# A change to a kernel

A Trainium2 kernel in raw Bass. Each change is traced through the code before it is run; then its result is given, and at the end why.

## The inputs

From the reference program:

~~~python
kernel_name = 'mk_sandwich_d1_jaxref_r8_bd52fb'
_drawn_inputs = setup_inputs
def setup_inputs(seed: int=0):
    np.random.seed(seed)
    _w = jnp.asarray
    def _L0_attn_setup():
        import jax, jax.numpy as jnp
        import numpy as np
        B, S, E, H = (2, 256, 256, 16)
        NOPE, ROPE, VD = (128, 64, 128)
        QH = NOPE + ROPE
        LORA = 64
        ROPE_THETA = 10000.0
        EPS = 1e-06
        def _rope(xp, cos, sin):
            d2 = xp.shape[-1] // 2
            x1, x2 = (xp[..., :d2], xp[..., d2:])
            return jnp.concatenate([x1 * cos - x2 * sin, x2 * cos + x1 * sin], axis=-1)
        key = jax.random.key(seed)
        ks = jax.random.split(key, 5)
        sd = lambda n: 1.0 / np.sqrt(n)
        return {'x': jax.random.normal(ks[0], (B, S, E), jnp.float32), 'wq': jax.random.normal(ks[1], (E, H * QH), jnp.float32) * sd(E), 'wkv_a': jax.random.normal(ks[2], (E, LORA + ROPE), jnp.float32) * sd(E), 'wkv_b': jax.random.normal(ks[3], (LORA, H * (NOPE + VD)), jnp.float32) * sd(LORA), 'wo': jax.random.normal(ks[4], (H * VD, E), jnp.float32) * sd(H * VD), 'kv_norm_scale': jnp.ones((LORA,), jnp.float32)}
    _L0_attn_in = _L0_attn_setup()
    def _L0_ffn_setup():
        import jax, jax.numpy as jnp
        import numpy as np
        B, S, H = (1, 128, 256)
        F = 128
        E = 16
        K = 2
        NS = 1
        ROUTE_SCALE = 1.0
        key = jax.random.key(seed)
        ks = jax.random.split(key, 8)
        def w(k, shape, fan_in):
            return jax.random.normal(k, shape, jnp.float32) * fan_in ** (-0.5)
        return {'hidden_states': jax.random.normal(ks[0], (B, S, H), jnp.float32), 'gate_w': w(ks[1], (H, E), H), 'expert_bias': jnp.zeros((E,), jnp.float32), 'shared_gate_w': w(ks[2], (H, F * NS), H), 'shared_up_w': w(ks[3], (H, F * NS), H), 'shared_down_w': w(ks[4], (F * NS, H), F * NS), 'experts_gate_up': w(ks[5], (E, H, 2 * F), H), 'experts_down': w(ks[6], (E, F, H), F)}
    _L0_ffn_in = _L0_ffn_setup()
    _d = {'L0_attn_x': _L0_attn_in['x'], 'L0_attn_wq': _L0_attn_in['wq'], 'L0_attn_wkv_a': _L0_attn_in['wkv_a'], 'L0_attn_wkv_b': _L0_attn_in['wkv_b'], 'L0_attn_wo': _L0_attn_in['wo'], 'L0_attn_kv_norm_scale': _L0_attn_in['kv_norm_scale'], 'L0_ffn_gate_w': _L0_ffn_in['gate_w'], 'L0_ffn_expert_bias': _L0_ffn_in['expert_bias'], 'L0_ffn_shared_gate_w': _L0_ffn_in['shared_gate_w'], 'L0_ffn_shared_up_w': _L0_ffn_in['shared_up_w'], 'L0_ffn_shared_down_w': _L0_ffn_in['shared_down_w'], 'L0_ffn_experts_gate_up': _L0_ffn_in['experts_gate_up'], 'L0_ffn_experts_down': _L0_ffn_in['experts_down']}
    _x0 = _d['L0_attn_x']
    _d['L0_attn_x'] = jax.random.normal(jax.random.fold_in(jax.random.key(seed), 1), (1, 2048, 256), dtype=_x0.dtype)
    del _x0
    return _d
def setup_inputs(seed=0):
    import zlib
    import numpy as np
    out = dict(_drawn_inputs(seed))
    spreads = {'L0_attn_kv_norm_scale': (1.0, 0.2), 'L0_ffn_expert_bias': (0.0, 0.1)}
    factors = {}
    for name, (base, spread) in spreads.items():
        noise = np.random.default_rng([zlib.crc32(name.encode()), seed]).standard_normal(out[name].shape)
        drawn = base * np.exp(spread * noise) if base else spread * noise
        out[name] = jnp.asarray(drawn.astype(out[name].dtype))
    for name, factor in factors.items():
        out[name] = (out[name] * factor).astype(out[name].dtype)
    return out
~~~

## The kernel

This version passes the check below. Parts that the changes do not touch are left out, as marked.

~~~python
from contextlib import ExitStack
import concourse.bass as bass
from concourse import mybir
F32 = mybir.dt.float32
F16 = mybir.dt.float16
BF16 = mybir.dt.bfloat16
U32 = mybir.dt.uint32
ALU = mybir.AluOpType
ACT = mybir.ActivationFunctionType
AX = mybir.AxisListType
P = 128
S, E = 2048, 256
NT = S // P
KE = E // P
H, NOPE, ROPE, VD, LORA = 16, 128, 64, 128, 64
QH = NOPE + ROPE
DK = LORA + ROPE
NP = H // 2
CQ = 512
NC = S // CQ
TC = CQ // P
HG = 4
NG = H // HG
QB = 4 * NG
NE, F = 16, 128
NX = NE + 1
TOPK = 2
# ... lines 28 to 31 left out
LN_EPS, RMS_EPS = 1e-5, 1e-6
WS = 64.0
# ... lines 34 to 39 left out
C_ID, C_COS, C_SIN = 0, P, P + NT * ROPE // 2
# ... lines 41 to 46 left out
C_END = C_TILE + MT
C_TAB = C_END
def attention_moe(nc, x, wq, wkv_a, wkv_b, wo, kv_scale, gate_w, bias, sh_gate, sh_up, sh_down,
                  ex_gu, ex_down, c32_d, c16_d, out):
    with ExitStack() as ctx:
        def sb(name, shape, dt=F32):
            return ctx.enter_context(nc.sbuf_tensor(name, shape, dt))
        def sem(name):
            return ctx.enter_context(nc.semaphore(name))
        c32 = sb("c32", [P, C_END])
# ... lines 57 to 59 left out
        xnTh = sb("xnTh", [P, KE, S], F16)
        xnTl = sb("xnTl", [P, KE, S], F16)
        WQh = sb("WQh", [P, KE, H * DK], F16)
        WQl = sb("WQl", [P, KE, H * DK], F16)
# ... lines 64 to 71 left out
        st6 = sb("st6", [P, NT, 6])
        mv = sb("mv", [P, NT, 2])
        var = sb("var", [P, NT])
        std = sb("std", [P, NT])
        rstd = sb("rstd", [P, NT])
# ... lines 77 to 80 left out
        stg = sb("stg", [P, 2, 2, CQ], F16)
# ... lines 82 to 84 left out
        sig = sb("sig", [P, TC, NE])
        sgb = sb("sgb", [P, TC, NE])
# ... lines 87 to 101 left out
        B = sb("B", [P, 4096])
        C = sb("C", [P, 4096])
# ... lines 104 to 114 left out
        tails = [w[:, :, :].rearrange("p a b -> p (a b)")[:, 8 * 2 * CQ:].bitcast(F32) for w in (WEh, WEl)]
# ... lines 116 to 122 left out
        hl = B[:, 3712:3840].bitcast(F16).rearrange("p (r c) -> p r c", r=2)
        xgh = C[:, 0:256].bitcast(F16).rearrange("p (r k c) -> p r k c", r=2, k=KE)
        xgl = C[:, 256:512].bitcast(F16).rearrange("p (r k c) -> p r k c", r=2, k=KE)
# ... lines 126 to 141 stand in the diff
        Pacc = D[:, 0:2048].rearrange("p (r s q) -> p r s q", r=2, s=2)
        minus_m = D[:, 2048:4096].rearrange("p (r s q) -> p r s q", r=2, s=2)
        stage = xnTl[:, :, :].rearrange("p k s -> p (k s)").bitcast(F32)[:, 0:2 * RAW].rearrange("p (r c) -> p r c", r=2)
# ... lines 145 to 156 left out
        identb, mask_qk, mask_kq, negident, zerob, before, onesb = (c16[:, i * P:(i + 1) * P] for i in range(7))
# ... lines 158 to 161 left out
        ps = ctx.enter_context(nc.psum_tensor("ps", [P, 8, 512], F32))
        BK_X, BK_O, BK_M = 4, 6, 7
        in_const, in_wa, in_wq, in_wkvb, in_wo = map(sem, ("in_const", "in_wa", "in_wq", "in_wkvb", "in_wo"))
        in_x = [sem(f"in_x_{g}") for g in range(NC)]
        var_ready, std_ready = map(sem, ("var_ready", "std_ready"))
        xn_ready, xt_ready, xh_done, xl_done = map(sem, ("xn_ready", "xt_ready", "xh_done", "xl_done"))
        kva_ready, kva_done = map(sem, ("kva_ready", "kva_done"))
        kfin_ready, kt_ready, kh_done, kl_done = map(sem, ("kfin_ready", "kt_ready", "kh_done", "kl_done"))
        wt_ready, wt_done, wf_ready, wfh_done, wfl_done = map(sem, (
            "wt_ready", "wt_done", "wf_ready", "wfh_done", "wfl_done"))
        small_hi, small_lo, pe_hi, pe_lo = map(sem, ("small_hi", "small_lo", "pe_hi", "pe_lo"))
        dve_seq = sem("dve_seq")
        qb_ready, lat_hi, lat_lo, x_free, rot_done, rot_hi, rot_lo = map(sem, (
            "qb_ready", "lat_hi", "lat_lo", "x_free", "rot_done", "rot_hi", "rot_lo"))
        tab_in = [sem(f"tab_in_{g}") for g in range(NC)]
        q_moved = [sem(f"q_moved_{i}") for i in range(4)]
        mx_ready, mx_free, m_ready, primed, seeded = map(sem, (
            "mx_ready", "mx_free", "m_ready", "primed", "seeded"))
        wide_ready, wide_done = map(sem, ("wide_ready", "wide_done"))
        st_ready, exp_done, pv_done, sum_done, l_done, o_free = map(sem, (
            "st_ready", "exp_done", "pv_done", "sum_done", "l_done", "o_free"))
# ... lines 183 to 195 stand in the diff
        xg_in = [sem(f"xg_in_{r}") for r in range(XR)]
        res_out = [sem(f"res_out_{r}") for r in range(XR)]
        ex_ready, exh_done, exl_done, gu_ready, silu_done, h_ready, ht_ready, hh_done, hl_done, dn_done, yo_ready = map(
            sem, ("ex_ready", "exh_done", "exl_done", "gu_ready", "silu_done", "h_ready", "ht_ready", "hh_done",
# ... lines 200 to 204 left out
        def tiles_of(qc):
            return TC * (qc + 1)
        def units(qc):
            return 2 * tiles_of(qc)
        def units_by(slot, qc, nq):
            U, slots = units(nq), 3 * tiles_of(qc)
            return min(U, slot + min(slot, max(U - slots, 0)))
        def spread_slots(qc, p):
# ... lines 213 to 231 stand in the diff
            return 3 * tiles_of(qc) - 3
# ... lines 233 to 236 left out
        x_tiles = x.rearrange("b (t p) e -> p (b t) e", p=P)
# ... lines 238 to 253 left out
        def xn2_of(qc, w):
            return (xn3 if qc == NC - 1 else xnb)[w].bitcast(F16).rearrange("p (k t) -> p k t", k=KE)
# ... lines 256 to 263 left out
        def _(sp):
# ... lines 265 to 274 left out
            sp.dma_start(tab_c, rope_d[:, :, 0:CQ]).then_inc(tab_in[0], 16)
            sp.wait_ge(wf_ready, H)
            sp.dma_start(tab_d, rope_d[:, :, CQ:2 * CQ]).then_inc(tab_in[1], 16)
# ... lines 278 to 283 stand in the diff
            def move_rot(G, i):
                sp.wait_ge(rot_lo, 2 * G + i + 1)
                rows = slice(LORA + HR * i, LORA + HR * (i + 1))
                for s in range(HG):
# ... lines 288 to 293 stand in the diff
                        move_lat(G, i)
# ... lines 295 to 305 left out
            def rows_of(qc, lnt, x1):
                tiles = slice(qc * TC, (qc + 1) * TC)
                sp.wait_ge(xn2_ready, (qc + 1) * TC)
                sp.dma_start(xn2_tiles[:, tiles, :], lnt).then_inc(rows_out, 16)
                sp.dma_start(x1_tiles[:, tiles, :], x1).then_inc(rows_out, 16)
            for qc in range(NC):
# ... lines 312 to 320 left out
                for p in range(NP):
# ... lines 322 to 324 left out
                    if qc and p == 1:
                        rows_of(qc - 1, yb, xb)
# ... lines 327 to 344 stand in the diff
                sp.dma_start(xg[:, n % XR, :], xn2_tiles[:, n, :]).then_inc(row_in[n % XR], 16)
# ... lines 346 to 450 left out
        def _(act):
# ... lines 452 to 458 left out
            def copy(dst, src, scale=1.0):
                return nc.scalar.activation(dst, src, ACT.Copy, scale=scale)
# ... lines 461 to 497 left out
            def seed(qc, p, kt):
                if kt >= tiles_of(qc):
                    p, kt = p + 1, kt - tiles_of(qc)
                if kt == 0:
                    act.wait_ge(wide_done, 2 * (qc * NP + p) + 2)
                c0, bk = max(kt - TC * qc, 0) * P, 2 * (kt % ST_RING)
                act.wait_ge(exp_done, CR_EXP - ST_RING + first_kt(qc) + p * tiles_of(qc) + kt + 1)
# ... lines 505 to 512 stand in the diff
                    act.wait_ge(q_moved[slot - 2], moved(G, slot - 2))
# ... lines 514 to 524 stand in the diff
                copy(OT[:, bass.ds(p * CQ, CQ)], ps[:, BK_O, :]).then_inc(o_free, 1)
            def scores_to_probs(qc, p):
# ... lines 527 to 530 left out
                for kt in range(KT):
# ... lines 532 to 534 left out
                    act.wait_ge(pv_done, n + 1)
# ... lines 536 to 541 stand in the diff
                        values_out(qc, p - 1)
# ... lines 543 to 573 stand in the diff
                for i in range(2):
                    if G < 2 * NG:
# ... lines 576 to 579 left out
            for qc in range(NC):
                if qc == NC - 1:
                    act.wait_ge(shared_in, 80)
                    copy(WEh[:, NE, :], stage[:, 0, :], WS).then_inc(raw_hi, 1)
# ... lines 584 to 596 stand in the diff
                def turned(j):
# ... lines 598 to 603 left out
                    act.wait_ge(rows_out, 32 * qc)
# ... lines 605 to 620 stand in the diff
                copy(xgh[:, r], ps[:, r, 0:E].rearrange("p (k c) -> p k c", k=KE)).then_inc(exh_done, 1)
# ... lines 622 to 648 left out
            for k in range(GT, GT + 3):
# ... lines 650 to 656 stand in the diff
                    t, acc = g * TC + j, parts_of(g, 0)[:, j]
                    ins = nc.scalar.activation(acc, acc, ACT.Identity, bias=shiftb[:, t:t + 1], scale=rstd[:, t:t + 1])
# ... lines 659 to 662 left out
        def _(dve):
            steps = [0]
            def link(ins):
                steps[0] += 1
                ins.then_inc(dve_seq, 1)
                dve.wait_ge(dve_seq, steps[0])
# ... lines 669 to 686 left out
            roots = [0]
            def inv_std(n, eps, scale=1.0, src=None, first=0):
                src = mv[:, first:n, 1] if src is None else src
# ... lines 690 to 738 left out
            for g in range(H):
# ... lines 740 to 751 left out
                if g == PE_AFTER:
                    dve.wait_ge(pe_hi, 4)
                    for k in range(KE):
                        for x in range(2):
                            V.scalar_tensor_tensor(
                                out=rope_cols(WQl, k, x), in0=rope_raw(k, x), scalar=WS, in1=rope_cols(WQh, k, x),
                                op0=ALU.mult, op1=ALU.subtract).then_inc(pe_lo, 1)
            dve.wait_ge(wf_ready, H)
# ... lines 760 to 767 stand in the diff
                if G >= 2:
                    dve.wait_ge(rot_lo, 2 * G - 2)
                dve.wait_ge(qb_ready, 4 * G + 3)
                V.tensor_tensor(q[:, 0], ps[:, 2, :], tab[:, 0], ALU.mult)
                V.tensor_tensor(q[:, 2], ps[:, 2, :], tab[:, 1], ALU.mult).then_inc(x_free, 1)
                dve.wait_ge(qb_ready, 4 * G + 4)
# ... lines 774 to 801 stand in the diff
                s, i4, kc = j // (U // 2), j % (U // 2) // (qc + 1), j % (qc + 1)
                w = CQ if kc < qc else P * (i4 + 1)
# ... lines 804 to 815 left out
            def pair(qc, p):
# ... lines 817 to 821 left out
                for slot in range(3 * KT + 1):
# ... lines 823 to 826 left out
                    if ahead:
                        for s in range(2):
                            if slot == spreads[s]:
# ... lines 830 to 844 stand in the diff
                dve.wait_ge(sum_done, CR_SUM + first_kt(qc) + (p + 1) * tiles_of(qc))
                V.tensor_reduce(Lp[:, bass.ds(2 * p, 2), :],
                                Pacc[:, p % 2].rearrange("p s (b c) -> p s b c", c=32),
                                AX.X, ALU.add, apply_transpose=True).then_inc(l_done, 1)
# ... lines 849 to 853 left out
            def layer_norm(src, dst, done=None, first=0, n=TC):
                moments(src, n, first)
                inv_std(n, LN_EPS, first=first)
                for j in range(first, n):
                    ins = V.tensor_scalar(dst[:, j, :], src[:, j, :], mv[:, j, 0:1], rstd[:, j:j + 1],
                                          ALU.subtract, ALU.mult)
                if done is None:
# ... lines 861 to 912 stand in the diff
            def normalised(qc, j):
                for b in range(2):
# ... lines 915 to 917 left out
                    V.tensor_tensor(On_of(qc)[:, j % 2, 512 * b:512 * b + 512].rearrange("p (h c) -> p h c", c=LORA),
# ... lines 919 to 931 stand in the diff
                                ALU.subtract).then_inc(x2l_done, 1)
            def choose(qc, part):
                tiles = slice(qc * TC, (qc + 1) * TC)
                if part == 0:
                    dve.wait_ge(sig_ready, qc + 1)
                    link(V.tensor_tensor(sgb[:, :, :], sig[:, :, :],
                                         biasb[:, :].unsqueeze(1).broadcast_to([P, TC, NE]), ALU.add))
                if part == 1:
                    for j in range(TC):
                        ins = V.max(top8[:, j, :], sgb[:, j, :])
                    link(ins)
                if part == 2:
                    for j in range(TC):
                        ins = V.max_index(idx8[:, j, :], top8[:, j, :], sgb[:, j, :])
                    link(ins)
                    link(V.tensor_copy(idxf[:, :, :], idx8[:, :, :]))
                if part == 3:
                    iota4 = iota.unsqueeze(1).broadcast_to([P, TC, NE])
                    for k in range(TOPK):
                        ins = V.tensor_tensor(pick[:, k, tiles, :], iota4,
                                              idxf[:, :, k:k + 1].broadcast_to([P, TC, NE]), ALU.is_equal)
                    link(ins)
                    V.tensor_tensor(pickb[:, :, :], pick[:, 0, tiles, :], pick[:, 1, tiles, :],
                                    ALU.add).then_inc(pickb_ready, 1)
            def shares(qc, part):
                tiles = slice(qc * TC, (qc + 1) * TC)
                if part == 0:
                    for k in range(TOPK):
                        ins = V.tensor_tensor(scr_p[:, k], pick[:, k, tiles, :], sig[:, :, :], ALU.mult)
                    link(ins)
                    for k in range(TOPK):
                        ins = V.tensor_reduce(share[:, tiles, k], scr_p[:, k], AX.X, ALU.add)
                    link(ins)
                if part == 1:
                    link(V.tensor_tensor(rsum[:, 0, :], share[:, tiles, 0], share[:, tiles, 1], ALU.add))
                    link(V.tensor_scalar(rsum[:, 0, :], rsum[:, 0, :], 1e-20, None, ALU.add))
                    link(V.reciprocal(rsum[:, 1, :], rsum[:, 0, :]))
                    link(V.tensor_tensor(share[:, tiles, :], share[:, tiles, :],
# ... lines 970 to 982 stand in the diff
                                             ALU.add))
                if part == 2:
# ... lines 985 to 1007 left out
            for qc in range(NC):
                if qc == NC - 1:
# ... lines 1010 to 1039 stand in the diff
            which, col = scr[:, 1536:1536 + MT], scr[:, 1600:1600 + MT]
# ... lines 1041 to 1156 left out
        def _(pe):
            T = nc.tensor
            def three(dst, ah, al, bh, bl, first=True, last=True):
                T.matmul(dst, ah, bh, start=first, stop=False)
                T.matmul(dst, ah, bl, start=False, stop=False)
                return T.matmul(dst, al, bh, start=False, stop=last)
# ... lines 1163 to 1185 left out
            for h in range(H + 1):
# ... lines 1187 to 1196 left out
                if h > 0:
# ... lines 1198 to 1207 left out
                    if g == KT_AFTER:
                        pe.wait_ge(kfin_ready, 1)
                        for t in range(NT):
                            ins = T.transpose(ps[:, t // TC, t % TC * P:(t % TC + 1) * P], kv[:, t, :], ident)
                            if t % TC == TC - 1:
# ... lines 1213 to 1219 stand in the diff
            def logits(qc, bank):
                pe.wait_ge(x2l_done, (qc + 1) * KE)
                for j in range(TC):
                    for k in range(KE):
                        tok = slice(j * P, (j + 1) * P)
# ... lines 1225 to 1227 left out
            def ranks(qc, bank):
                pe.wait_ge(pickb_ready, qc + 1)
                pk = pickb[:, :, :].rearrange("p t e -> p (t e)")
                T.matmul(ps[:, bank, 64:64 + TC * NE], before, pk, start=True, stop=True)
                T.matmul(ps[:, bank, 64 + TC * NE:64 + 2 * TC * NE], onesb, pk, start=True,
                         stop=True).then_inc(rank_ready, 1)
            def project(G, b, bank):
                tok = slice(G // NG * CQ, (G // NG + 1) * CQ)
                cols = slice((G % NG * 4 + b) * P, (G % NG * 4 + b + 1) * P)
                for k in range(KE):
# ... lines 1238 to 1244 stand in the diff
                for b in range(2 * ST_RING):
                    ins = T.matmul(ps[:, b, :], zerob, c16[:, 0:CQ], start=True, stop=True)
                ins.then_inc(primed, 1)
# ... lines 1248 to 1292 left out
            def pair(qc, p):
# ... lines 1294 to 1297 left out
                def between(slot):
                    if nq < NC and slot < 3 * KT:
                        for j in range(units_by(slot, qc, nq), units_by(slot + 1, qc, nq)):
                            max_unit(nq, np_, j)
# ... lines 1302 to 1338 stand in the diff
                    scores(qc, p, kt, 1)
# ... lines 1340 to 1365 left out
            for qc in range(NC):
# ... lines 1367 to 1397 left out
                turn_out(0)
# ... lines 1399 to 1404 stand in the diff
                    if j + 2 < TC:
# ... lines 1406 to 1525 left out
~~~

## The check

Each version is built for the chip and then run in the instruction-level simulator with its race detector on. The run must end, and the outputs must be finite and agree with the reference within bounds. A version can fail by a data race, a semaphore race, a deadlock, NaN or inf, wrong values, a read of memory that it has not written, or a refusal by the build. The simulator fills memory that was never written with NaN and refuses most reads of bytes that still belong to an earlier tile. The race detector takes semaphore waits and drains, with what follows from them, as order. Queue order serves between TensorE's matmuls and transposes, except in the row-tile case below; on another engine it does not order a compute instruction's write after an earlier compute instruction's read, whatever the distance. It also counts as data races, when nothing orders them, two engines on one PSUM bank and 32-partition quadrant, reads included; two matmuls from different row tiles of one tiling mode into one bank and quadrant; and two Pool instructions in which different Q7 cores both read or both write the same 16 partitions, the cores being counted from each operand's start partition. A wait on an engine's compute instruction covers its earlier compute instructions. Most reads of SBUF or PSUM bytes last written under another tensor's name are refused, padding included.

## Change 1, to the kernel above

~~~diff
--- before.py
+++ after.py
@@ -126,16 +126,15 @@
         scr = C[:, 1024:4096]
         mapf = D[:, 0:2 * P].rearrange("p (k c) -> p k c", k=2)
         sel_t = D[:, 512:512 + 2 * MT].rearrange("p (k m) -> p k m", k=2)
-        xr3, ysb3, lnt3, x13 = (B[:, i * TC * E:(i + 1) * TC * E].rearrange("p (t e) -> p t e", t=TC) for i in range(4))
+        ysb3, x13 = (B[:, i * TC * E:(i + 1) * TC * E].rearrange("p (t e) -> p t e", t=TC) for i in range(2))
         xn3 = [D[:, i * CQ:(i + 1) * CQ] for i in range(2)]
         yb, xb = (t[:, 0:TC * E].rearrange("p (t e) -> p t e", t=TC) for t in tails)
         xnb = [t[:, TC * E:TC * E + CQ] for t in tails]
-        ra, rc = (t[:, TC * E + CQ:TC * E + 2 * CQ] for t in tails)
-        rb = c32[:, C_COS + 2 * CQ:C_COS + 3 * CQ]
+        ra, rc = (t[:, TC * E + CQ:TC * E + CQ + CQ // 2] for t in tails)
         tab_c = c32[:, C_COS:C_COS + 2 * CQ].rearrange("p (w q) -> p w q", w=2)
         tab_d = D[:, 0:2 * CQ].rearrange("p (w q) -> p w q", w=2)
         first_rot = B[:, :].rearrange("p (r i q) -> p r i q", r=2, i=4)
-        first_stg = C[:, 0:2048].bitcast(F16).rearrange("p (r w q) -> p r w q", r=4, w=2)
+        first_stg = C[:, :].bitcast(F16).rearrange("p (r w q) -> p r w q", r=8, w=2)
         wkvb_raw = C[:, :].rearrange("p (h c) -> p h c", h=H)
         OT = C[:, :]
         wo_raw = D[:, 0:4096].rearrange("p (h e) -> p h e", h=H)
@@ -183,13 +182,13 @@
         raw_gu_in = [sem(f"raw_gu_in_{r}") for r in range(2)]
         raw_dn_in = [sem(f"raw_dn_in_{r}") for r in range(2)]
         shared_in, raw_hi, raw_lo = map(sem, ("shared_in", "raw_hi", "raw_lo"))
-        den_read = sem("den_read")
+        den_read, log_out = sem("den_read"), sem("log_out")
         den_ready, t1_ready, on_ready, t2_ready, ont_ready, mo_ready, ysb_ready = map(sem, (
             "den_ready", "t1_ready", "on_ready", "t2_ready", "ont_ready", "mo_ready", "ysb_ready"))
         xr_in, xn2_ready, xt2_ready, x2h_done, x2l_done = map(sem, (
             "xr_in", "xn2_ready", "xt2_ready", "x2h_done", "x2l_done"))
-        log_ready, sig_ready, pickb_ready, rank_ready, rank_read, where_ready = map(sem, (
-            "log_ready", "sig_ready", "pickb_ready", "rank_ready", "rank_read", "where_ready"))
+        log_ready, sig_ready, pickb_ready, rank_ready, where_ready = map(sem, (
+            "log_ready", "sig_ready", "pickb_ready", "rank_ready", "where_ready"))
         map_zero, map_in, map_back, rows_out = map(sem, ("map_zero", "map_in", "map_back", "rows_out"))
         sel_ready, tok_ready, tok_done, res_ready = map(sem, ("sel_ready", "tok_ready", "tok_done", "res_ready"))
         row_in = [sem(f"row_in_{r}") for r in range(XR)]
@@ -213,19 +212,22 @@
             nq = qc + (p == NP - 1)
             first = units(nq) // 2 + 3 - (nq > qc == 0) * 2
             if Q_IN_LOOP(qc):
-                first = max(first, 13)
+                first = max(first, 15)
             return first, min(units(nq) + 2, 3 * tiles_of(qc))
+        def sum_slot(qc, p):
+            return min(units(qc + (p == NP - 1) if qc < NC - 1 else qc) + 3, 3 * tiles_of(qc) - 1)
         def Q_IN_LOOP(qc):
             return qc in (1, 2)
         HR = ROPE // 2
         def moved(G, slot):
-            return (G + 1) * (32 if slot < 2 else 64)
+            early, later = min(G + 1, 2 * NG), max(G + 1 - 2 * NG, 0)
+            return early * (16 if slot < 2 else 64) + later * (32 if slot < 2 else 128)
         def qt(qc, h, w):
             if qc % 2:
                 return QT_A[:, h, w]
             return QT_W[h // 8][:, h % 8, w]
         def stage_of(G, slot):
-            return first_stg[:, slot] if G < 2 * NG else stg[:, slot % 2]
+            return first_stg[:, G % 2 * 4 + slot] if G < 2 * NG else stg[:, slot % 2]
         def table_of(qc):
             return tab_d if qc == 1 else tab_c
         def late(qc):
@@ -278,6 +280,8 @@
             def move_lat(G, i):
                 sp.wait_ge(lat_lo, 2 * G + i + 1)
                 for s in range(2):
+                    if s == 0 and G < 2 * NG:
+                        continue
                     h = G % NG * HG + 2 * i + s
                     sp.dma_start(qt(G // NG, h, slice(0, 2))[0:LORA],
                                  stage_of(G, i)[LORA * s:LORA * (s + 1)]).then_inc(q_moved[i], 16)
@@ -288,6 +292,15 @@
                     h = G % NG * HG + s
                     sp.dma_start(qt(G // NG, h, slice(0, 2))[rows],
                                  stage_of(G, 2 + i)[HR * s:HR * (s + 1)]).then_inc(q_moved[2 + i], 16)
+            def move_half(G, i):
+                sp.wait_ge(rot_lo, 2 * G + i + 1)
+                for x in range(2):
+                    rows = slice(LORA + HR * x, LORA + HR * (x + 1))
+                    for s in range(HG):
+                        h = G % NG * HG + s
+                        st = stage_of(G, 2 + i)[HR * s:HR * (s + 1)].rearrange("p w (x q) -> p w x q", x=2)
+                        sp.dma_start(qt(G // NG, h, slice(0, 2))[rows][:, :, i * CQ // 2:(i + 1) * CQ // 2],
+                                     st[:, :, x]).then_inc(q_moved[2 + i], 16)
             for G in range(2 * NG + 1):
                 for i in range(2):
                     if G < 2 * NG:
@@ -327,18 +340,18 @@
                     if Q_IN_LOOP(qc):
                         G = (qc + 1) * NG + p // 2
                         for i in range(2):
-                            (move_rot if p % 2 else move_lat)(G, i)
+                            (move_half if p % 2 else move_lat)(G, i)
                     if qc < NC - 1 and p == NP - 2:
                         if qc:
                             sp.wait_ge(rows_out, 32 * qc)
                         sp.dma_start(xb, x_tiles[:, qc * TC:(qc + 1) * TC, :]).then_inc(xr_in, 16)
                     if qc == 1 and p == NP - 1:
-                        sp.wait_ge(x_free, 2 * 3 * NG)
+                        sp.wait_ge(rot_lo, 2 * 3 * NG)
                         sp.dma_start(tab_c, rope_d[:, :, 3 * CQ:4 * CQ]).then_inc(tab_in[3], 16)
             sp.wait_ge(pv_done, CR_PV + first_kt(NC))
             sp.wait_ge(sum_done, CR_SUM + first_kt(NC))
-            sp.dma_start(xr3, x_tiles[:, (NC - 1) * TC:NC * TC, :]).then_inc(xr_in, 16)
-            rows_of(NC - 1, lnt3, x13)
+            sp.dma_start(x13, x_tiles[:, (NC - 1) * TC:NC * TC, :]).then_inc(xr_in, 16)
+            rows_of(NC - 1, ysb3, x13)
             def load_own(n):
                 if n >= XR:
                     sp.wait_ge(ex_ready, n - XR + 1)
@@ -505,8 +518,8 @@
                 copy(ps[:, bk:bk + 2, c0:], minus_m[:, p % 2, :, c0:]).then_inc(seeded, 1)
             def stage_free(G, slot):
                 if G < 2 * NG:
-                    if G:
-                        act.wait_ge(q_moved[slot], moved(G - 1, slot))
+                    if G > 1:
+                        act.wait_ge(q_moved[slot], moved(G - 2, slot))
                 elif slot < 2:
                     act.wait_ge(q_moved[slot + 2], moved(G - 1, slot + 2))
                 else:
@@ -514,11 +527,15 @@
             def lat_high(G, i, bank):
                 act.wait_ge(qb_ready, 4 * G + i + 1)
                 stage_free(G, i)
-                copy(stage_of(G, i)[:, 0], ps[:, bank, :], 1 / WS).then_inc(lat_hi, 1)
+                if G < 2 * NG:
+                    copy(qt(G // NG, G % NG * HG + 2 * i, 0)[0:LORA], ps[0:LORA, bank, :], 1 / WS)
+                    copy(stage_of(G, i)[LORA:, 0], ps[LORA:, bank, :], 1 / WS).then_inc(lat_hi, 1)
+                else:
+                    copy(stage_of(G, i)[:, 0], ps[:, bank, :], 1 / WS).then_inc(lat_hi, 1)
             def rot_high(G, i):
                 act.wait_ge(rot_done, 2 * G + i + 1)
                 stage_free(G, 2 + i)
-                src = first_rot[:, G % 2, 2 * i] if G < 2 * NG else (ra, rc)[i]
+                src = first_rot[:, G % 2, 2 * i] if G < 2 * NG else ps[:, BK_M, :]
                 copy(stage_of(G, 2 + i)[:, 0], src).then_inc(rot_hi, 1)
             def values_out(qc, p):
                 act.wait_ge(pv_done, CR_PV + first_kt(qc) + (p + 1) * tiles_of(qc))
@@ -536,6 +553,8 @@
                     act.wait_ge(sum_done, n + 1)
                     nc.scalar.activation(Pr[:, kt % P_RING, :, c0:], ps[:, 2 * (kt % ST_RING):2 * (kt % ST_RING) + 2, c0:],
                                          ACT.Exp, scale=SM_SCALE).then_inc(exp_done, 1)
+                    if Q_IN_LOOP(qc) and p % 2 and kt in (1, 3):
+                        rot_high(G, kt // 2)
                     if p < NP - 1 or kt < KT - ST_RING:
                         seed(qc, p, kt + ST_RING)
                     if kt == LAG - 1 and p:
@@ -543,31 +562,28 @@
                     if qc == NC - 1 and kt in cuts:
                         cut_expert(p, cuts.index(kt))
                     if Q_IN_LOOP(qc):
-                        if p % 2 == 0 and kt in (0, 2):
-                            lat_high(G, kt // 2, BK_M)
-                        if p % 2 and kt in (3, 4):
-                            rot_high(G, kt - 3)
-                    if qc and (p, kt) in ((0, 2), (0, 6)):
-                        act.wait_ge(var_ready, 2 + 2 * (qc - 1) + (kt == 6) + 1)
-                        nc.scalar.activation(std[:, 0:TC], var[:, 0:TC], ACT.Sqrt).then_inc(std_ready, 1)
+                        if p % 2 == 0 and kt in (0, 3):
+                            lat_high(G, kt // 3, BK_M)
                     if qc and p in (2, 3) and kt == KT - 1:
                         xn2_high(qc - 1, p - 2, BK_M)
                     if qc and p == 4 and kt == KT - 1:
-                        sigmoids(qc - 1, BK_M)
+                        logits_out(qc - 1, BK_M)
             def cut_expert(p, r):
                 act.wait_ge(raw_gu_in[1 - r], (p + 1) * 16)
                 act.wait_ge(raw_dn_in[1 - r], (p + 1) * 16)
                 copy(WEh[:, 2 * p + r, :], stage[:, 1 - r, :], WS).then_inc(raw_hi, 1)
-            def root(j, r):
-                act.wait_ge(var_ready, 2 + 2 * (NC - 1) + 2 * j + r + 1)
+            def root(qc, j, r):
+                act.wait_ge(var_ready, 2 + (qc * TC + j) * 2 + r + 1)
                 nc.scalar.activation(std[:, j:j + 1], var[:, j:j + 1], ACT.Sqrt).then_inc(std_ready, 1)
             def xn2_high(qc, k, bank):
                 act.wait_ge(xt2_ready, qc * KE + k + 1)
                 copy(xn2_of(qc, 0)[:, k, :], ps[:, bank, :]).then_inc(x2h_done, 1)
-            def sigmoids(qc, bank):
+            def logits_out(qc, bank):
                 act.wait_ge(log_ready, qc + 1)
-                nc.scalar.activation(sig[:, :, :].rearrange("p t e -> p (t e)"), ps[:, bank, 0:TC * NE],
-                                     ACT.Sigmoid, scale=1 / WS).then_inc(sig_ready, 1)
+                copy(sgb[:, :, :].rearrange("p t e -> p (t e)"), ps[:, bank, 0:TC * NE], 1 / WS).then_inc(log_out, 1)
+            def sigmoids(qc):
+                act.wait_ge(log_out, qc + 1)
+                nc.scalar.activation(sig[:, :, :], sgb[:, :, :], ACT.Sigmoid).then_inc(sig_ready, 1)
             act.wait_ge(pe_lo, 4)
             act.wait_ge(wfl_done, H)
             for G in range(2 * NG + 1):
@@ -584,13 +600,17 @@
                 act.wait_ge(primed, qc + 1)
                 for kt in range(ST_RING):
                     seed(qc, 0, kt)
-                if qc == 0:
+                if qc:
+                    root(qc - 1, TC - 1, 1)
+                else:
                     for i in range(4):
                         act.wait_ge(q_moved[i], moved(2 * NG - 1, i))
                 for p in range(NP):
                     if qc == NC - 1 and p == NP // 2:
                         act.wait_ge(rows_out, 32 * qc)
                     scores_to_probs(qc, p)
+                if qc:
+                    sigmoids(qc - 1)
                 values_out(qc, NP - 1)
                 act.wait_ge(sum_done, CR_SUM + first_kt(qc + 1))
                 OnT = OnT_of(qc)
@@ -605,16 +625,16 @@
                 for j in range(TC):
                     if j + 1 < TC:
                         turned(j + 1)
-                    if qc == NC - 1 and j:
-                        root(j - 1, 1)
+                    if j:
+                        root(qc, j - 1, 1)
                     act.wait_ge(mo_ready, qc * TC + j + 1)
                     copy((ysb3 if qc == NC - 1 else yb)[:, j, :], ps[:, j % 2, 0:E]).then_inc(ysb_ready, 1)
-                    if qc == NC - 1:
-                        root(j, 0)
-            root(TC - 1, 1)
+                    root(qc, j, 0)
+            root(NC - 1, TC - 1, 1)
             for k in range(KE):
                 xn2_high(NC - 1, k, 4 + k)
-            sigmoids(NC - 1, 6)
+            logits_out(NC - 1, 6)
+            sigmoids(NC - 1)
             def x_high(n, r):
                 act.wait_ge(ex_ready, n + 1)
                 act.wait_ge(gu_ready, n + 1)
@@ -650,7 +670,7 @@
                 step(k, k % XR, GT // XR, k)
             def last_norm(k, g, first, n):
                 tiles = slice(g * TC + first, g * TC + n)
-                act.wait_ge(var_ready, 2 + 2 * (NC - 1) + 2 * TC + k + 1)
+                act.wait_ge(var_ready, 2 + 2 * NT + k + 1)
                 nc.scalar.activation(std[:, tiles], var[:, tiles], ACT.Sqrt).then_inc(std_ready, 1)
                 act.wait_ge(shift_ready, k + 1)
                 for j in range(first, n):
@@ -760,8 +780,15 @@
             def lat_low(G, i, bank):
                 dve.wait_ge(lat_hi, 2 * G + i + 1)
                 st = stage_of(G, i)
-                V.scalar_tensor_tensor(out=st[:, 1], in0=ps[:, bank, :], scalar=1 / WS, in1=st[:, 0],
-                                       op0=ALU.mult, op1=ALU.subtract).then_inc(lat_lo, 1)
+                if G < 2 * NG:
+                    q = qt(G // NG, G % NG * HG + 2 * i, slice(0, 2))
+                    V.scalar_tensor_tensor(out=q[0:LORA, 1], in0=ps[0:LORA, bank, :], scalar=1 / WS,
+                                           in1=q[0:LORA, 0], op0=ALU.mult, op1=ALU.subtract)
+                    V.scalar_tensor_tensor(out=st[LORA:, 1], in0=ps[LORA:, bank, :], scalar=1 / WS, in1=st[LORA:, 0],
+                                           op0=ALU.mult, op1=ALU.subtract).then_inc(lat_lo, 1)
+                else:
+                    V.scalar_tensor_tensor(out=st[:, 1], in0=ps[:, bank, :], scalar=1 / WS, in1=st[:, 0],
+                                           op0=ALU.mult, op1=ALU.subtract).then_inc(lat_lo, 1)
             def first_turns(G):
                 tab, q = table_of(G // NG), first_rot[:, G % 2]
                 dve.wait_ge(tab_in[G // NG], 16)
@@ -774,28 +801,25 @@
                 V.tensor_tensor(q[:, 1], ps[:, 3, :], tab[:, 1], ALU.mult)
                 V.tensor_tensor(q[:, 3], ps[:, 3, :], tab[:, 0], ALU.mult).then_inc(x_free, 1)
             def turns(G, slot):
+                i, part = (slot - 3) // 7, (slot - 3) % 7
+                half = slice(i * CQ // 2, (i + 1) * CQ // 2)
                 tab = table_of(G // NG)
-                if slot == 3:
-                    dve.wait_ge(tab_in[G // NG], 16)
-                    dve.wait_ge(qb_ready, 4 * G + 3)
-                    V.tensor_tensor(ra, ps[:, BK_M, :], tab[:, 0], ALU.mult)
-                    V.tensor_tensor(rc, ps[:, BK_M, :], tab[:, 1], ALU.mult).then_inc(x_free, 1)
-                if slot == 8:
-                    dve.wait_ge(x_free, 2 * G + 1)
-                    dve.wait_ge(qb_ready, 4 * G + 4)
-                    link(V.tensor_tensor(rb, ps[:, BK_M, :], tab[:, 1], ALU.mult))
-                if slot == 9:
-                    V.tensor_tensor(ra, ra, rb, ALU.subtract).then_inc(rot_done, 1)
-                    dve.wait_ge(rot_done, 2 * G + 1)
-                    V.tensor_tensor(rb, ps[:, BK_M, :], tab[:, 0], ALU.mult).then_inc(x_free, 1)
-                if slot == 10:
-                    dve.wait_ge(x_free, 2 * G + 2)
-                    V.tensor_tensor(rc, rc, rb, ALU.add).then_inc(rot_done, 1)
-                if slot in (15, 17):
-                    i = (slot - 15) // 2
+                one, two = ps[:, BK_M, 0:CQ // 2], ps[:, BK_M, CQ // 2:]
+                if part == 0 and i < 2:
+                    if i == 0:
+                        dve.wait_ge(tab_in[G // NG], 16)
+                    dve.wait_ge(qb_ready, 4 * G + 3 + i)
+                    V.tensor_tensor(ra, one, tab[:, 0, half], ALU.mult)
+                    link(V.tensor_tensor(rc, one, tab[:, 1, half], ALU.mult))
+                    link(V.tensor_tensor(one, two, tab[:, 1, half], ALU.mult))
+                if part == 1 and i < 2:
+                    V.tensor_tensor(one, ra, one, ALU.subtract)
+                    link(V.tensor_tensor(two, two, tab[:, 0, half], ALU.mult))
+                    V.tensor_tensor(two, rc, two, ALU.add).then_inc(rot_done, 1)
+                if part == 4 and i < 2:
                     st = stage_of(G, 2 + i)
                     dve.wait_ge(rot_hi, 2 * G + i + 1)
-                    V.tensor_tensor(st[:, 1], (ra, rc)[i], st[:, 0], ALU.subtract).then_inc(rot_lo, 1)
+                    V.tensor_tensor(st[:, 1], ps[:, BK_M, :], st[:, 0], ALU.subtract).then_inc(rot_lo, 1)
             def maxima(qc, p, j):
                 U = units(qc)
                 n0 = first_unit(qc) + p * U
@@ -830,15 +854,15 @@
                                 widen(nq, np_, s)
                     if slot == 3 * KT:
                         continue
-                    if slot == units(qc) // 4 + 1 and p:
+                    if slot == sum_slot(qc, p) and p:
                         part_sums(qc, p - 1)
                     if Q_IN_LOOP(qc):
-                        if p % 2 == 0 and slot in (5, 12):
-                            lat_low(G, slot // 12, BK_M)
-                        if p % 2:
+                        if p % 2 == 0 and slot in (5, 13):
+                            lat_low(G, slot // 13, BK_M)
+                        if p % 2 and slot >= 3:
                             turns(G, slot)
-                    if qc:
-                        block_norm(qc - 1, p, slot)
+                    if qc and p in (3, 4) and slot == 0:
+                        xn2_low(qc - 1, p - 3, BK_M)
                     if qc == NC - 1 and slot % 3 == 2 and kt in (KT - 6, KT - 3):
                         cut_expert(p, int(kt == KT - 3))
             def part_sums(qc, p):
@@ -861,52 +885,6 @@
                     link(ins)
                 else:
                     ins.then_inc(done, 1)
-            def aggregate():
-                for j in range(TC):
-                    ins = V.bn_aggr(mv[:, j, :], st6[:, j, :])
-                link(ins)
-                V.tensor_scalar(var[:, 0:TC], mv[:, 0:TC, 1], 1.0, LN_EPS, ALU.mult, ALU.add).then_inc(var_ready, 1)
-            def inverted():
-                roots[0] += 1
-                dve.wait_ge(std_ready, roots[0])
-                link(V.reciprocal(rstd[:, 0:TC], std[:, 0:TC]))
-            def block_norm(qc, p, slot):
-                if p == 0:
-                    if slot < TC:
-                        dve.wait_ge(ysb_ready, qc * TC + slot + 1)
-                        ins = V.bn_stats(st6[:, slot, :], yb[:, slot, :])
-                        if slot == TC - 1:
-                            link(ins)
-                    if slot == TC:
-                        aggregate()
-                    if slot == 11:
-                        inverted()
-                        dve.wait_ge(xr_in, 16 * (qc + 1))
-                    if 13 <= slot < 13 + TC:
-                        j = slot - 13
-                        link(V.tensor_scalar(yb[:, j, :], yb[:, j, :], mv[:, j, 0:1], rstd[:, j:j + 1],
-                                             ALU.subtract, ALU.mult))
-                        link(V.tensor_tensor(xb[:, j, :], xb[:, j, :], yb[:, j, :], ALU.add))
-                        ins = V.bn_stats(st6[:, j, :], xb[:, j, :])
-                        if j == TC - 1:
-                            link(ins)
-                    if slot == 13 + TC:
-                        aggregate()
-                if p == 1:
-                    if slot == 0:
-                        inverted()
-                    if 0 < slot <= TC:
-                        j = slot - 1
-                        V.tensor_scalar(yb[:, j, :], xb[:, j, :], mv[:, j, 0:1], rstd[:, j:j + 1],
-                                        ALU.subtract, ALU.mult).then_inc(xn2_ready, 1)
-                if p in (3, 4) and slot == 0:
-                    xn2_low(qc, p - 3, BK_M)
-                if p == 5 and slot in (1, 2, 3, 4):
-                    choose(qc, slot - 1)
-                if p == 6 and slot in (0, 1, 2, 3):
-                    places(qc, slot, BK_M)
-                if p == 6 and slot in (5, 6):
-                    shares(qc, slot - 5)
             scr_p = scr_r[:, 0:128].rearrange("p (k t e) -> p k t e", k=TOPK, t=TC)
             scr_c = scr_r[:, 128:192].rearrange("p (t e) -> p t e", t=TC)
             scr_s = scr_r[:, 192:208]
@@ -919,13 +897,15 @@
                                     ps[:, 4 + b, :].rearrange("p (h c) -> p h c", c=LORA),
                                     rL[:, 8 * b:8 * b + 8, j:j + 1].broadcast_to([P, 8, LORA]),
                                     ALU.mult).then_inc(on_ready, 1)
-            def first_norm(j):
-                dve.wait_ge(ysb_ready, (NC - 1) * TC + j + 1)
-                layer_norm(ysb3, lnt3, first=j, n=j + 1)
-                dve.wait_ge(xr_in, 16 * NC)
-                link(V.tensor_tensor(x13[:, j, :], xr3[:, j, :], lnt3[:, j, :], ALU.add))
-            def second_norm(j):
-                layer_norm(x13, lnt3, xn2_ready, first=j, n=j + 1)
+            def first_norm(qc, j):
+                y, x1 = (ysb3, x13) if qc == NC - 1 else (yb, xb)
+                dve.wait_ge(ysb_ready, qc * TC + j + 1)
+                layer_norm(y, y, first=j, n=j + 1)
+                dve.wait_ge(xr_in, 16 * (qc + 1))
+                link(V.tensor_tensor(x1[:, j, :], x1[:, j, :], y[:, j, :], ALU.add))
+            def second_norm(qc, j):
+                y, x1 = (ysb3, x13) if qc == NC - 1 else (yb, xb)
+                layer_norm(x1, y, xn2_ready, first=j, n=j + 1)
             def xn2_low(qc, k, bank):
                 dve.wait_ge(x2h_done, qc * KE + k + 1)
                 V.tensor_tensor(xn2_of(qc, 1)[:, k, :], ps[:, bank, :], xn2_of(qc, 0)[:, k, :],
@@ -970,13 +950,9 @@
                                          rsum[:, 1, :].unsqueeze(2).broadcast_to([P, TC, TOPK]), ALU.mult))
             def places(qc, part, bank):
                 tiles = slice(qc * TC, (qc + 1) * TC)
-                ranks = xn2_of(qc, 1)[:, 0, 0:4 * TC * NE].bitcast(F32)
-                rank = ranks.rearrange("p (w t e) -> p w t e", w=2, t=TC)
-                if part == 0:
+                rank = ps[:, bank, 64:64 + 2 * TC * NE].rearrange("p (w t e) -> p w t e", w=2, t=TC)
+                if part == 1:
                     dve.wait_ge(rank_ready, qc + 1)
-                    V.tensor_copy(ranks, ps[:, bank, 64:64 + 2 * TC * NE]).then_inc(rank_read, 1)
-                    dve.wait_ge(rank_read, qc + 1)
-                if part == 1:
                     for j in range(TC):
                         V.tensor_tensor(place[:, j, :], rank[:, 0, j, :], counts[:, j % 2, :], ALU.add)
                         link(V.tensor_tensor(counts[:, (j + 1) % 2, :], rank[:, 1, j, :], counts[:, j % 2, :],
@@ -1010,30 +986,39 @@
                     dve.wait_ge(raw_hi, 1)
                     V.scalar_tensor_tensor(out=WEl[:, NE, :], in0=stage[:, 0, :], scalar=WS, in1=WEh[:, NE, :],
                                            op0=ALU.mult, op1=ALU.subtract).then_inc(raw_lo, 1)
+                if qc:
+                    second_norm(qc - 1, TC - 1)
                 for p in range(NP):
                     if qc == NC - 1 and p == NP // 2:
                         dve.wait_ge(rows_out, 32 * qc)
                     pair(qc, p)
                 part_sums(qc, NP - 1)
+                if qc:
+                    for part in range(4):
+                        choose(qc - 1, part)
                 dve.wait_ge(pv_done, CR_PV + first_kt(qc + 1))
                 dve.wait_ge(den_ready, qc + 1)
                 V.reciprocal(rL[:, :, :].rearrange("p h j -> p (h j)"), ps[:, BK_M, 0:H * TC]).then_inc(den_read, 1)
                 dve.wait_ge(den_read, qc + 1)
                 normalised(qc, 0)
                 normalised(qc, 1)
+                if qc:
+                    for part in range(1, 4):
+                        places(qc - 1, part, 2)
+                    shares(qc - 1, 0)
+                    shares(qc - 1, 1)
                 for j in range(TC):
                     if j + 2 < TC:
                         normalised(qc, j + 2)
-                    if qc == NC - 1:
-                        first_norm(j)
-                        if j + 1 < TC:
-                            second_norm(j)
-            second_norm(TC - 1)
+                    first_norm(qc, j)
+                    if j + 1 < TC:
+                        second_norm(qc, j)
+            second_norm(NC - 1, TC - 1)
             for k in range(KE):
                 xn2_low(NC - 1, k, 4 + k)
             for part in range(4):
                 choose(NC - 1, part)
-            for part in range(4):
+            for part in range(1, 4):
                 places(NC - 1, part, 6)
             n_tiles, ends = scr[:, 256:256 + NE], [scr[:, 288 + 16 * i:304 + 16 * i] for i in range(2)]
             end = ends[(NE.bit_length() - 1) % 2]
@@ -1213,7 +1198,7 @@
                                 ins.then_inc(kt_ready, 1)
             def turn_xn2(qc, k, bank):
                 pe.wait_ge(xn2_ready, (qc + 1) * TC)
-                src = lnt3 if qc == NC - 1 else yb
+                src = ysb3 if qc == NC - 1 else yb
                 for j in range(TC):
                     ins = T.transpose(ps[:, bank, j * P:(j + 1) * P], src[:, j, k * P:(k + 1) * P], ident)
                 ins.then_inc(xt2_ready, 1)
@@ -1238,7 +1223,16 @@
                     ins = three(ps[:, bank, :], WQh[:, k, cols], WQl[:, k, cols], xnTh[:, k, tok], xnTl[:, k, tok],
                                 k == 0, k == KE - 1)
                 ins.then_inc(qb_ready, 1)
+            def project_half(G, i):
+                tok = slice(G // NG * CQ + i * CQ // 2, G // NG * CQ + (i + 1) * CQ // 2)
+                for x in range(2):
+                    cols = slice((G % NG * 4 + 2 + x) * P, (G % NG * 4 + 3 + x) * P)
+                    for k in range(KE):
+                        ins = three(ps[:, BK_M, x * CQ // 2:(x + 1) * CQ // 2], WQh[:, k, cols], WQl[:, k, cols],
+                                    xnTh[:, k, tok], xnTl[:, k, tok], k == 0, k == KE - 1)
+                ins.then_inc(qb_ready, 1)
             def group_in(G):
+                pe.wait_ge(lat_lo, 2 * G + 2)
                 for i in range(4):
                     pe.wait_ge(q_moved[i], moved(G, i))
             def prime():
@@ -1302,37 +1296,33 @@
                     if nq < NC and slot in spreads:
                         s = spreads.index(slot)
                         if s == 0 and Q_IN_LOOP(qc):
-                            pe.wait_ge(x_free if p % 2 else lat_lo, 2 * G + 2)
+                            pe.wait_ge(rot_lo if p % 2 else lat_lo, 2 * G + 2)
                         elif s == 0 and qc == NC - 1 and p in (3, 4):
                             pe.wait_ge(x2l_done, (qc - 1) * KE + p - 2)
                         elif s == 0 and qc == NC - 1 and p == 5:
-                            pe.wait_ge(sig_ready, qc)
-                        elif s == 0 and qc == NC - 1 and p == 6:
-                            pe.wait_ge(rank_read, qc)
+                            pe.wait_ge(log_out, qc)
                         else:
                             pe.wait_ge(wide_done, 2 * (nq * NP + np_) + s)
                         spread(nq, np_, s)
-                    if Q_IN_LOOP(qc) and slot in (1, 7):
-                        b = 2 * (p % 2) + slot // 7
-                        if slot == 7:
-                            pe.wait_ge(x_free if p % 2 else lat_lo, 2 * G + 1)
+                    if Q_IN_LOOP(qc) and slot in (1, 8):
+                        if slot == 8:
+                            pe.wait_ge(rot_lo if p % 2 else lat_lo, 2 * G + 1)
                         elif p in (3, 4):
                             pe.wait_ge(x2l_done, (qc - 1) * KE + p - 2)
                         elif p == 5:
-                            pe.wait_ge(sig_ready, qc)
-                        elif p == 6:
-                            pe.wait_ge(rank_read, qc)
+                            pe.wait_ge(log_out, qc)
                         elif p:
                             pe.wait_ge(wide_done, 2 * (qc * NP + p) + 2)
-                        project(G, b, BK_M)
-                    if qc and 2 <= p <= 5 and slot == late(qc):
+                        if p % 2:
+                            project_half(G, slot // 8)
+                        else:
+                            project(G, slot // 8, BK_M)
+                    if qc and 2 <= p <= 4 and slot == late(qc):
                         pe.wait_ge(wide_done, 2 * (nq * NP + np_) + 2)
                         if p <= 3:
                             turn_xn2(qc - 1, p - 2, BK_M)
                         if p == 4:
                             logits(qc - 1, BK_M)
-                        if p == 5:
-                            ranks(qc - 1, BK_M)
                 for kt in range(KT):
                     scores(qc, p, kt, 0)
                     between(3 * kt)
@@ -1399,6 +1389,8 @@
                 pe.wait_ge(den_read, qc + 1)
                 turn_on(0)
                 turn_out(1)
+                if qc:
+                    ranks(qc - 1, 2)
                 for j in range(TC):
                     if j + 1 < TC:
                         turn_on(j + 1)
~~~

### Trace

1. Hunks in order.
 - Views: `lnt3`, `xr3` and `rb` go; `ysb3`, `x13` become B columns 0:1024 and 1024:2048; `ra`, `rc` shrink to 256 columns; `first_stg` becomes eight slots over all of C.
 - Semaphores: `log_out` added, `rank_read` removed.
 - Slots: first spread slot at least 15; `sum_slot` added; `moved` has new counts; `stage_of` uses `G % 2 * 4 + slot`.
 - SP: `move_lat` skips s = 0 for G < 8; `move_half` added; the `tab_c` reload waits on `rot_lo`; the last x goes to `x13`.
 - ACT: `stage_free` waits one group further back; `lat_high` writes `qt` directly for one head; `rot_high` reads bank 7; roots per tile; logits go through `sgb`, sigmoid moves to the block end.
 - DVE: split `lat_low`, half-width `turns` in bank 7, `block_norm` removed, `first_norm`/`second_norm` for every block, `choose`/`places`/`shares` at the block end.
 - PE: `project_half`, `group_in` with `lat_lo`, ranks in bank 2, changed waits.

2. Sizes of the stage. `r=8, w=2`, q = 512 gives 8192 fp16, which is 4096 fp32, exactly C. G = 0 uses slots 0..3, G = 1 slots 4..7, G = 2 slots 0..3 again. C also held `wkvb_raw`; ACT waits `wfl_done, H` first. The unseen folding lines decide whether all heads are dead then; `tab_d` overwriting `wo_raw` after `wf_ready, H` is consistent with it.

3. Counts of `moved`. Early latent groups issue one DMA per slot (s = 0 skipped): 16 each. Early rope groups issue four: 64. Late ones issue 2 (32) and, by `move_half`, 2 × 4 (128). For G = 7: 8·16 = 128 and 8·64 = 512. For G = 8: 160 and 640. All totals agree with the DMAs issued.

4. Does the early stage wait still identify the right DMAs? The old code was `if G: act.wait_ge(q_moved[slot], moved(G - 1, slot))`. Group G's stage was written only after every earlier DMA on that semaphore had landed, so no later DMA could be issued into the count. The new line is `if G > 1: act.wait_ge(q_moved[slot], moved(G - 2, slot))`.
 - G = 0 and G = 1: no wait. SP issues `move_lat(0, 0)` after `lat_lo` 1, +16 on `q_moved[0]`. ACT and DVE then fill slot 4 for G = 1, and SP, after `sp.wait_ge(lat_lo, 3)`, issues `move_lat(1, 0)`, again +16 on `q_moved[0]`. Nothing printed in SP makes the second wait for the first.
 - G = 2: ACT waits `q_moved[0] >= 16`, meant as DMA 0 done. DMA 1 may be in flight or finished. Its increments count the same, so 16 can come from group 1 or from a mixture.

5. Can a queue order close that? Both DMAs are issued from SP. The Trainium skill's DMA page states that completion is not FIFO per issuing engine, and that when two DMAs in flight share one semaphore, a wait can pass before the earlier one has landed; it asks for one semaphore per in-flight slot. So the wait at 16 does not establish that slot 0 of `first_stg` has been read.
 The rope slots have the same shape: four DMAs of group 0 and four of group 1 on `q_moved[2]`, waited at 64 for G = 2.

6. Could another engine hold group G − 1's issue until group G − 2's DMA has landed? That issue needs `lat_lo`, hence `lat_high`, hence `qb_ready` from PE. PE's `group_in` waits `q_moved[i], moved(G, i)`, but its early call sites are in left-out lines. A `group_in(0)` before `project(1)` would not serve: it waits for the DMAs of `move_rot(0, i)`, which SP issues only after `move_lat(1, i)`, and that needs `project(1)`. DVE's printed early waits (`tab_in`, `qb_ready`, `rot_lo`, `lat_hi`) name no `q_moved`. On the printed lines the finding stays open. A `group_in(G)` with a later group in flight would have the same ambiguity.

7. Direct latent writes. ACT writes `qt(...)[0:LORA]` from `ps[0:LORA]`, DVE waits `lat_hi`, writes row 1, then the stage half with `lat_lo`. `group_in` waits `lat_lo, 2 * G + 2`, covering both DVE instructions. Partitions 0:64 and 64:128 match head s = 0 and s = 1.

8. `turns`. Slots 3, 4, 7 serve i = 0 and 10, 11, 14 serve i = 1. `one` becomes x2·sin, then `ra - one`; `two` becomes x2·cos, then `rc + two`. Each instruction has one PSUM input, and the links separate the overwrites. Rewriting `rc` at slot 10 follows `rot_hi`, which follows `rot_done`. PE's slot 8 waits `rot_lo 2G+1`, produced at DVE slot 7; ACT supplies `rot_hi` at kt = 1. The spread at 15 or later waits `rot_lo 2G+2`, from slot 14. No cycle appears there. `move_half` writes columns `i*256:(i+1)*256` of both rope halves, which agrees with `project_half`.

9. Norm counts. DVE order is first(0), second(0), …, first(3), second(3) in the next block; ACT's `2 + (qc * TC + j) * 2 + r + 1` has the same order, and 2 + 2·16 precedes `last_norm`. `yb` is rewritten in place with links. `xb` is loaded after `rows_out` and read after `xr_in, 16 * (qc + 1)`.

10. Router at the block end. `logits_out` increments `log_out`, and `sigmoids` waits it; `choose` overwrites `sgb` after `sig_ready`. Ranks write bank 2 after `pickb_ready`; `places` waits `rank_ready` in part 1, and `normalised(qc, 2)` increments `on_ready` after it. PE's transposes of that tile presumably wait it before `prime` reuses bank 2; those lines are left out. `turn_on` follows `den_read`, the bank 7 release, which suggests that it does not use bank 2.

11. `ysb3`/`x13` lower in B live until the transposes and row DMAs finish. Later users of B are mostly left out, so this stays a lesser uncertainty.

12. Weighing: the ambiguous `q_moved` wait comes first, in the initial projection phase at G = 2, and does not depend on data. The rest closed or depends on unseen lines. The forecast is a semaphore race at `stage_free`, where increments from group G − 1 can meet the wait meant for group G − 2; a pass would need an unseen PE wait between the groups.

Verdict before the run: it fails with a semaphore race (chance of passing: 25 in 100).

### Result

The version failed with a semaphore race.

~~~text
SemaphoreRace: Activation (I-2276) waits for semaphore $142 q_moved_0 >= 16, which can be met by SP (I-65) (incremented it to 16) and also by SP (I-69) (incremented it to 32): on hardware the wait may pass after either.
~~~

## Trying a fix

Step 4 found it: Activation's `q_moved_0 >= 16` is `stage_free` at G = 2; SP's I-65 and I-69 are likely the head DMAs of groups 0 and 1. The second must be issued after the first has landed; the rope moves share the slip.

~~~diff
--- before.py
+++ after.py
@@ -279,4 +279,6 @@
             sp.dma_start(tab_d, rope_d[:, :, CQ:2 * CQ]).then_inc(tab_in[1], 16)
             def move_lat(G, i):
+                if 0 < G < 2 * NG:
+                    sp.wait_ge(q_moved[i], moved(G - 1, i))
                 sp.wait_ge(lat_lo, 2 * G + i + 1)
                 for s in range(2):
@@ -287,4 +289,6 @@
                                  stage_of(G, i)[LORA * s:LORA * (s + 1)]).then_inc(q_moved[i], 16)
             def move_rot(G, i):
+                if 0 < G < 2 * NG:
+                    sp.wait_ge(q_moved[2 + i], moved(G - 1, 2 + i))
                 sp.wait_ge(rot_lo, 2 * G + i + 1)
                 rows = slice(LORA + HR * i, LORA + HR * (i + 1))
~~~

SP now issues group G's moves on a semaphore only after all of group G - 1's have counted, so later increments follow the ones that `stage_free` and `group_in` count. Activation keeps its two-group distance. SP waits only on DMAs it issued earlier, so no cycle arises, and no count changes. The remaining risk is a second fault in the block-end routing, bank 2 or B, whose other users stand in left-out lines. Chance of passing: 77 in 100.

The patched version failed with a data race.

~~~text
RaceCondition: Single-core race (core 0)
WRITE(B) without proper synchronization with prior op READ(B) which is PE instruction #5223, but this WRITE is only synchronized with PE instructions through #5222. The current op is SDMA packets on HWDGE queue of SP (qSPDynamicHW) engines 0,1,2,3,4,5,6,7,8,9,10,11,12,13,14,15 (#300 on engine 0).
Prior Instruction I-15371 :  PE Matmult wait:S[xn2_ready]>=16 out=[dt.float32@ps_set+2048:[[4096, 128], [1, 128]]] in=[dt.float32@c32_set:[[1778, 128], [1, 128]], dt.float32@B_set:[[4096, 128], [1, 128]]] start_tensor_calc=True stop_tensor_calc=True is_transpose=True tile_size=(128, 128) tile_position=(0, 0) 
[cut]
~~~

### A second try, on top of the first

The first fault is gone; one that it hid now shows. PE instruction #5223, I-15371, is `turn_xn2`'s first transpose of block 3: `xn2_ready >= 16`, output offset 2048, which is bank 4, and input at column 0 of B, hence `ysb3`. An SP DMA writes those columns, ordered only through PE's #5222; the rest of the message is cut. The writer is likely the expert row load `xg`, whose view stands in left-out lines. Change 1 set this off: the transposes used to read `lnt3` at columns 2048:3072, while `xr3` and the raw `ysb3` below were dead once `xn2_ready` was complete. A repair must keep the normalised rows and `x13` clear of early SP loads. Columns 2048:4096 served exactly those two roles before, which needs no wait on each left-out load.

~~~diff
--- before.py
+++ after.py
@@ -127,5 +127,5 @@
         mapf = D[:, 0:2 * P].rearrange("p (k c) -> p k c", k=2)
         sel_t = D[:, 512:512 + 2 * MT].rearrange("p (k m) -> p k m", k=2)
-        ysb3, x13 = (B[:, i * TC * E:(i + 1) * TC * E].rearrange("p (t e) -> p t e", t=TC) for i in range(2))
+        ysb3, x13 = (B[:, i * TC * E:(i + 1) * TC * E].rearrange("p (t e) -> p t e", t=TC) for i in (2, 3))
         xn3 = [D[:, i * CQ:(i + 1) * CQ] for i in range(2)]
         yb, xb = (t[:, 0:TC * E].rearrange("p (t e) -> p t e", t=TC) for t in tails)
~~~

The final transposes and row DMAs again read the columns that `lnt3` and `x13` held, so the early SP load no longer meets #5223. In-place normalisation stays. The new risk is an earlier first write there: the x load and Activation's copy. Both follow `pv_done` and `sum_done` for the whole last block, which should cover B's previous readers. `hl` overlapped `x13` before too. A further fault in the expert phase remains possible. Chance of passing: 83 in 100.

The patched version passed the check.

The pass confirms both mends together, though the patched version was not run on a chip. SP's waits cure the shared count, giving up any overlap of two early groups' moves on one semaphore; separate semaphores per stage half would be another place. Moving `ysb3` and `x13` to columns 2048:4096 cures the B race and keeps in-place normalisation. That `xg` is the writer was a guess at left-out lines, and no run tested the first patch's rope hunk alone.

## Why change 1 failed

The rule is the DMA page's: completion has no order per issuing engine, so a count short of the total of two DMAs in flight on one semaphore does not say which has landed. Before the change ACT waited for group G - 1 before refilling the stage, so the next group's DMA could not yet be issued into the count.

The second fault has its own rule: columns may be refilled only after their last reader on every engine. SP's wait for `xn2_ready` in `rows_of` covers DVE's reads and writes of the rows, but PE's transposes start only after that same count, so this wait does not order them before SP's following loads; the second message shows that nothing else ordered #5223 before the write. The lower columns of B held only data that was dead by then, and this protected them until `ysb3` became the transposes' source there.

On hardware the values could come out wrong: by the DMA page a wait on the shared semaphore can pass early, so ACT could overwrite a stage still being read. Not run on a chip.

The trace in hindsight. The forecast was right for the first fault. Steps 4 and 5 decided it. Step 6 left open an unseen PE wait between groups; the message settles that no such order exists for this wait. The slots 3, 4, 7 and 10, 11, 14 of step 8 recount correctly, as do 128, 512, 160 and 640 in step 3. Steps 2, 6, 10 and 11 rested on left-out lines. Step 11 called the lower part of B a lesser uncertainty; the second run showed a real race there, and the patched version passed once `ysb3` and `x13` stood higher in B.

To carry over. When a DMA staging buffer is doubled and its wait moves back one group, check that each buffer in flight has its own completion semaphore, or that the later group's DMA is issued only after the wait has passed or after the earlier DMAs that it counts have landed, because otherwise the later group's DMA can meet a shared count. When a buffer moves to other columns, check also which later loads reuse them, and that each of these is ordered after the last reader there.
